# Ordering the reuse of the shared staging buffer `tbuf` between the layer-1 node stores and the layer-2 index preparation

A Trainium2 kernel in raw Bass, reviewed for correctness before it was run.

## The reference

~~~python
import numpy as np
import jax
import jax.numpy as jnp
def _softmax(x, axis=-1):
    return jax.nn.softmax(x, axis=axis)
def _gelu(x):
    return jax.nn.gelu(x, approximate=True)
def _silu(x):
    return jax.nn.silu(x)
def _sigmoid(x):
    return jax.nn.sigmoid(x)
def _layernorm(x, axis=-1, eps=1e-05):
    m = jnp.mean(x, axis=axis, keepdims=True)
    v = jnp.var(x, axis=axis, keepdims=True)
    return (x - m) / jnp.sqrt(v + eps)
def _scatter_add(tgt, idx, src, axis=0):
    return tgt.at[idx].add(src)
def _segment_sum(src, seg, n):
    return jax.ops.segment_sum(src, seg, n)
kernel_name = 'mk_gnn_preln_d4_gnn_r8_2a85a8'
def setup_inputs(seed: int=0):
    np.random.seed(seed)
    _w = jnp.asarray
    def _rec_inputs():
        import jax
        import jax.numpy as jnp
        _gk = jax.random.key(seed)
        x = -0.0005121 + 1.001 * jax.random.normal(jax.random.fold_in(_gk, 1), (12500, 32), jnp.float32)
        _s = jax.random.randint(jax.random.fold_in(_gk, 2), (100000,), 0, 12500, jnp.int32)
        _d = jax.random.randint(jax.random.fold_in(_gk, 3), (100000,), 0, 12500, jnp.int32)
        _loop = jnp.arange(12500, dtype=jnp.int32)
        src = jnp.concatenate([_s, _d, _loop])
        dst = jnp.concatenate([_d, _s, _loop])
        _o = jnp.argsort(dst, stable=True)
        src = src[_o]
        dst = dst[_o]
        edge_type_16 = jax.random.randint(jax.random.fold_in(_gk, 13), (212500,), 0, 16, jnp.int32)
        edge_type_86 = jax.random.randint(jax.random.fold_in(_gk, 14), (212500,), 0, 86, jnp.int32)
        edge_weight = jax.random.uniform(jax.random.fold_in(_gk, 15), (212500,), jnp.float32, 0.0, 1)
        edge_weight1 = jax.random.uniform(jax.random.fold_in(_gk, 16), (212500, 1), jnp.float32, 0.0, 1)
        return (x, src, dst, edge_type_16, edge_type_86, edge_weight, edge_weight1)
    x, src, dst, edge_type_16, edge_type_86, edge_weight, edge_weight1 = _rec_inputs()
    def _L0_gnn_setup():
        import jax, jax.numpy as jnp
        import numpy as np
        N = 12500
        E = 200000
        IN = 32
        OUT = 32
        R = 16
        B = 8
        key = jax.random.key(seed)
        k = jax.random.split(key, 7)
        inputs = jax.random.normal(k[0], (N, IN), jnp.float32)
        weight = jax.random.normal(k[1], (B, IN, OUT), jnp.float32) * (1.414 * (2.0 / (IN + OUT)) ** 0.5)
        w_comp = jax.random.normal(k[2], (R, B), jnp.float32) * (1.414 * (2.0 / (R + B)) ** 0.5)
        norm = jax.random.uniform(k[3], (E, 1), jnp.float32)
        src = jax.random.randint(k[4], (E,), 0, N)
        dst = jax.random.randint(k[5], (E,), 0, N)
        rel_type = jax.random.randint(k[6], (E,), 0, R)
        return {'inputs': inputs, 'weight': weight, 'w_comp': w_comp, 'norm': norm, 'src': src, 'dst': dst, 'rel_type': rel_type}
    _L0_gnn_all = _L0_gnn_setup()
    _L0_gnn_in = {k: v for k, v in _L0_gnn_all.items() if k in ('weight', 'w_comp')}
    del _L0_gnn_all
    def _L1_gnn_setup():
        import jax, jax.numpy as jnp
        import numpy as np
        N_NODES = 12500
        N_EDGES = 400000
        D_IN = 32
        D_OUT = 32
        K = 3
        key = jax.random.key(seed)
        k1, k2, k3, k4 = jax.random.split(key, 4)
        x = jax.random.normal(k1, (N_NODES, D_IN), dtype=jnp.float32)
        edge_index = jax.random.randint(k2, (2, N_EDGES), 0, N_NODES, dtype=jnp.int32)
        edge_weight = jax.random.uniform(k3, (N_EDGES,), dtype=jnp.float32)
        W = jax.random.normal(k4, (K, D_IN, D_OUT), dtype=jnp.float32) * 0.1
        b = jnp.zeros((D_OUT,), dtype=jnp.float32)
        return {'x': x, 'edge_index': edge_index, 'edge_weight': edge_weight, 'W': W, 'b': b}
    _L1_gnn_all = _L1_gnn_setup()
    _L1_gnn_in = {k: v for k, v in _L1_gnn_all.items() if k in ('W', 'b')}
    del _L1_gnn_all
    def _L2_gnn_setup():
        import jax, jax.numpy as jnp
        import numpy as np
        N_NODES = 6250
        N_EDGES = 100000
        INP_DIM = 32
        OUT_DIM = 32
        ATTN_DIM = 32
        NUM_RELS = 86
        NUM_BASES = 16
        GAMMA = 0.0
        key = jax.random.key(seed)
        ks = jax.random.split(key, 12)
        return {'h': jax.random.normal(ks[0], (N_NODES, INP_DIM), jnp.float32), 'weight': jax.random.normal(ks[1], (NUM_BASES, INP_DIM, OUT_DIM), jnp.float32), 'w_comp': jax.random.normal(ks[2], (NUM_RELS, NUM_BASES), jnp.float32), 'self_loop_weight': jax.random.normal(ks[3], (INP_DIM, OUT_DIM), jnp.float32), 'A1_w': jax.random.normal(ks[4], (ATTN_DIM, INP_DIM), jnp.float32), 'A1_b': jax.random.normal(ks[5], (ATTN_DIM,), jnp.float32), 'A2_w': jax.random.normal(ks[6], (ATTN_DIM, INP_DIM), jnp.float32), 'A2_b': jax.random.normal(ks[7], (ATTN_DIM,), jnp.float32), 'rel_emb': jax.random.normal(ks[8], (NUM_RELS, ATTN_DIM), jnp.float32), 'src': jax.random.randint(ks[9], (N_EDGES,), 0, N_NODES, jnp.int32), 'dst': jax.random.randint(ks[10], (N_EDGES,), 0, N_NODES, jnp.int32), 'etype': jax.random.randint(ks[11], (N_EDGES,), 0, NUM_RELS, jnp.int32)}
    _L2_gnn_all = _L2_gnn_setup()
    _L2_gnn_in = {k: v for k, v in _L2_gnn_all.items() if k in ('weight', 'w_comp', 'self_loop_weight', 'A1_w', 'A1_b', 'A2_w', 'A2_b', 'rel_emb')}
    del _L2_gnn_all
    def _L3_gnn_setup():
        import jax, jax.numpy as jnp
        import numpy as np
        N_NODES = 12500
        key = jax.random.key(seed)
        k1, k2, k3 = jax.random.split(key, 3)
        x = jax.random.normal(k1, (N_NODES, 32), dtype=jnp.float32)
        src = jax.random.randint(k2, (200000,), 0, N_NODES, dtype=jnp.int64)
        dst = jax.random.randint(k3, (200000,), 0, N_NODES, dtype=jnp.int64)
        return {'x': x, 'src': src, 'dst': dst}
    _L3_gnn_all = _L3_gnn_setup()
    _L3_gnn_in = {k: v for k, v in _L3_gnn_all.items() if k in ()}
    del _L3_gnn_all
    return {'x': x, 'src': src, 'dst': dst, 'edge_type_16': edge_type_16, 'edge_type_86': edge_type_86, 'edge_weight': edge_weight, 'edge_weight1': edge_weight1, 'L0_gnn_weight': _L0_gnn_in['weight'], 'L0_gnn_w_comp': _L0_gnn_in['w_comp'], 'L1_gnn_W': _L1_gnn_in['W'], 'L1_gnn_b': _L1_gnn_in['b'], 'L2_gnn_weight': _L2_gnn_in['weight'], 'L2_gnn_w_comp': _L2_gnn_in['w_comp'], 'L2_gnn_self_loop_weight': _L2_gnn_in['self_loop_weight'], 'L2_gnn_A1_w': _L2_gnn_in['A1_w'], 'L2_gnn_A1_b': _L2_gnn_in['A1_b'], 'L2_gnn_A2_w': _L2_gnn_in['A2_w'], 'L2_gnn_A2_b': _L2_gnn_in['A2_b'], 'L2_gnn_rel_emb': _L2_gnn_in['rel_emb']}
def reference(x, src, dst, edge_type_16, edge_type_86, edge_weight, edge_weight1, L0_gnn_weight, L0_gnn_w_comp, L1_gnn_W, L1_gnn_b, L2_gnn_weight, L2_gnn_w_comp, L2_gnn_self_loop_weight, L2_gnn_A1_w, L2_gnn_A1_b, L2_gnn_A2_w, L2_gnn_A2_b, L2_gnn_rel_emb):
    import jax
    import jax.numpy as jnp
    def _L0_gnn_ref(inputs, weight, w_comp, norm, src, dst, rel_type):
        import jax, jax.numpy as jnp
        import numpy as np
        N = 12500
        E = 200000
        IN = 32
        OUT = 32
        R = 16
        B = 8
        n, in_feat = inputs.shape
        num_bases, _, out_feat = weight.shape
        w = jnp.matmul(w_comp, weight.reshape(in_feat, num_bases, out_feat))
        w = w.reshape(-1, in_feat, out_feat)
        h_rel = jnp.einsum('ni,rio->nro', inputs, w)
        msg = h_rel[src, rel_type] * norm
        h = jax.ops.segment_sum(msg, dst, num_segments=n)
        return h
    def _L1_gnn_ref(x, edge_index, edge_weight, W, b):
        import jax, jax.numpy as jnp
        import numpy as np
        N_NODES = 12500
        N_EDGES = 400000
        D_IN = 32
        D_OUT = 32
        K = 3
        src, dst = (edge_index[0], edge_index[1])
        n = x.shape[0]
        deg = jax.ops.segment_sum(edge_weight, dst, num_segments=n)
        dinv = jnp.where(deg > 0, jax.lax.rsqrt(jnp.maximum(deg, 1e-12)), 0.0)
        w_hat = -dinv[dst] * edge_weight * dinv[src]
        def prop(v):
            return jax.ops.segment_sum(w_hat[:, None] * v[src], dst, num_segments=n)
        Tx0 = x
        Tx1 = prop(Tx0)
        out = Tx0 @ W[0] + Tx1 @ W[1]
        Tx2 = 2.0 * prop(Tx1) - Tx0
        out = out + Tx2 @ W[2]
        out = out + b
        return jax.nn.relu(out)
    def _L2_gnn_ref(h, weight, w_comp, self_loop_weight, A1_w, A1_b, A2_w, A2_b, rel_emb, src, dst, etype):
        import jax, jax.numpy as jnp
        import numpy as np
        N_NODES = 6250
        N_EDGES = 100000
        INP_DIM = 32
        OUT_DIM = 32
        ATTN_DIM = 32
        NUM_RELS = 86
        NUM_BASES = 16
        GAMMA = 0.0
        E = src.shape[0]
        N = h.shape[0]
        x = h[src]
        y = h[dst]
        c = w_comp[etype]
        xb = jnp.einsum('ei,bio->ebo', x, weight)
        msg = jnp.einsum('eb,ebo->eo', c, xb)
        x_hat = x @ A1_w.T + A1_b
        y_hat = y @ A2_w.T + A2_b + rel_emb[etype]
        scale = jnp.sqrt(jnp.asarray(INP_DIM, h.dtype))
        a = jnp.tanh(jax.nn.relu(jnp.sum(x_hat * y_hat, axis=-1) / scale))
        a = jnp.where(a > GAMMA, a, jnp.zeros_like(a))
        nei = jax.ops.segment_sum(a[:, None] * msg, dst, num_segments=N)
        last_e = jax.ops.segment_max(jnp.arange(E, dtype=jnp.int32), dst, num_segments=N)
        last_e = jnp.clip(last_e, 0, E - 1)
        curr = h[src[last_e]] @ self_loop_weight
        in_deg = jax.ops.segment_sum(jnp.ones((E,), h.dtype), dst, num_segments=N)
        h_new = jnp.where((in_deg > 0)[:, None], nei + curr, jnp.zeros_like(nei))
        return jax.nn.relu(h_new)
    def _L3_gnn_ref(x, src, dst):
        import jax, jax.numpy as jnp
        import numpy as np
        N_NODES = 12500
        n = x.shape[0]
        msg_sum = jax.ops.segment_sum(x[src], dst, num_segments=n)
        deg = jax.ops.segment_sum(jnp.ones_like(dst, dtype=x.dtype), dst, num_segments=n)
        return msg_sum / jnp.maximum(deg, 1.0)[:, None]
    edge_index = jnp.stack([src, dst])
    h = jnp.maximum(_layernorm(x, axis=-1), 0.0)
    x = x + _L0_gnn_ref(h, L0_gnn_weight, L0_gnn_w_comp, edge_weight1, src, dst, edge_type_16)
    h = jnp.maximum(_layernorm(x, axis=-1), 0.0)
    x = x + _L1_gnn_ref(h, edge_index, edge_weight, L1_gnn_W, L1_gnn_b)
    h = jnp.maximum(_layernorm(x, axis=-1), 0.0)
    x = x + _L2_gnn_ref(h, L2_gnn_weight, L2_gnn_w_comp, L2_gnn_self_loop_weight, L2_gnn_A1_w, L2_gnn_A1_b, L2_gnn_A2_w, L2_gnn_A2_b, L2_gnn_rel_emb, src, dst, edge_type_86)
    h = jnp.maximum(_layernorm(x, axis=-1), 0.0)
    x = x + _L3_gnn_ref(h, src, dst)
    return x
_drawn_inputs = setup_inputs
def setup_inputs(seed=0):
    import zlib
    import numpy as np
    out = dict(_drawn_inputs(seed))
    spreads = {'L1_gnn_b': (0.0, 0.1)}
    factors = {}
    for name, (base, spread) in spreads.items():
        noise = np.random.default_rng([zlib.crc32(name.encode()), seed]).standard_normal(out[name].shape)
        drawn = base * np.exp(spread * noise) if base else spread * noise
        out[name] = jnp.asarray(drawn.astype(out[name].dtype))
    for name, factor in factors.items():
        out[name] = (out[name] * factor).astype(out[name].dtype)
    return out
~~~

## The kernel before

This version failed with a data race:

~~~text
RaceCondition: Single-core race (core 0)
WRITE(tbuf) without proper synchronization with prior op READ(tbuf) that updates block1_u_stored to 16, but this WRITE only waited on block1_u_stored >= 0. The prior op is SDMA packets on HWDGE queue of SP (qSPDynamicHW) engines 0,1,2,3,4,5,6,7,8,9,10,11,12,13,14,15 (#148 on engine 0).
Prior Instruction I-195 :  SP DMACopy wait:S[block1_u_ready]>=1 out=[dt.float32@nodes1_set:[[3136, 128], [1, 448]]] in=[dt.float32@tbuf_set:[[4356, 128], [1, 448]]] queue=qSPDynamicHW mode=Copy oob_is_err=True cce_op=AluOpType.bypass single_packet=False ant_dge_precooked=True  update:S[block1_u_stored]+=16
Current Instruction I-5506 : DVE TensorScalarPtr wait:S[types86_loaded]>=48 out=[dt.int32@tbuf_set:[[4356, 128], [1, 1664]]] in=[dt.int32@idx_a_set:[[1696, 128], [1, 1664]], 1] op0=AluOpType.bitwise_and reverse0=False op1=AluOpType.bypass reverse1=False apply_transpose=False is_tensor_scalar_addr=False is_scalar_tensor_tensor=False is_tensor_tensor_scan=False negate_second_output=False 
~~~

Parts that the change does not touch are left out, as marked.

~~~python
from contextlib import ExitStack
import numpy as np
import concourse.bass as bass
from concourse import mybir
from concourse.alu_op_type import AluOpType as ALU
F32 = mybir.dt.float32
I32 = mybir.dt.int32
BF16 = mybir.dt.bfloat16
ACT = mybir.ActivationFunctionType
X_AXIS = mybir.AxisListType.X
P = 128
N = 12500
E = 212500
D = 32
R0, B0 = 16, 8
R2, B2 = 86, 16
NT = (N + P - 1) // P
NPAD = NT * P
TAIL = N - (NT - 1) * P
CH = 8
GROUP = CH * P
NG = (E + GROUP - 1) // GROUP
SLOTS = 4
STEPS = NG // SLOTS
PER_SUM = SLOTS + NG
LAST = E - (NG - 1) * GROUP
LP, LC = LAST // CH, LAST % CH
IC = (NG + SLOTS) * CH
WIN = 80
SW = NPAD + P
SHIFT = 14
SCALE = -(-(1 << SHIFT) // WIN)
MORE = (N - 1) * SCALE >> SHIFT
assert GROUP * N // E < WIN <= P and N <= 1 << SHIFT and (MORE << SHIFT) + N < 1 << 24 and (MORE + 1) * WIN <= SW
HG = NG // 2
BT = 14
NB = NT // BT
FT = 2 * STEPS
RP = R2 // 2
PAIR = 2 * (D + 1)
ROW2 = PAIR + D + 1
NARROW = D + 4
BLOCK = BT * D
HALF = [(0, 21), (21, 22)]
WB_DMAS = 11
BUILD = [(0, 0, 7), (0, 7, 7), (0, 14, 7), (1, 21, 7), (1, 28, 7), (1, 35, 7), (1, 42, 1)]
NBUILD = len(BUILD)
BANKS = 4
HALF_DONE = [3, NBUILD]
EPS = 1e-5
FAR = -1.0e6
def gnn_kernel(nc, x, src, dst, et16, et86, ew, ew1, w0, comp0, w1, b1, w2, comp2, selfw,
               a1w, a1b, a2w, a2b, rel, out):
    def scratch(name, shape, dt=F32):
        return nc.dram_tensor(name, shape, dt, kind="Internal").ap()
# ... lines 56 to 61 left out
    with ctx:
        def sb(name, shape, dt=F32):
            return ctx.enter_context(nc.sbuf_tensor(name, shape, dt))
        def sem(name):
            return ctx.enter_context(nc.semaphore(name))
# ... lines 67 to 79 left out
        X = sb("X", [P, NT * D])
        H = sb("H", [P, FT * D])
        O = sb("O", [P, FT * D])
# ... lines 83 to 108 left out
        cent, sq = blocks[4:7], blocks[7:9]
        ubuf = [[O[:, BLOCK * j:BLOCK * (j + 1)] for j in range(NB)], blocks[0:NB]]
        t0buf = tbuf[:, 0, 0:2 * R0 * D].rearrange("p (a n) -> p a n", a=2)
        stat = sb("stat", [P, 3, 4, BT])
# ... lines 113 to 167 left out
        ps_wide = ctx.enter_context(nc.psum_tensor("ps_wide", [P, 4, 512], F32))
        ps_agg = ctx.enter_context(nc.psum_tensor("ps_agg", [P, 512], F32))
        ps_t = ctx.enter_context(nc.psum_tensor("ps_t", [P, 512], F32))
        ps_z = ctx.enter_context(nc.psum_tensor("ps_z", [P, 512], F32))
        ps_h = ctx.enter_context(nc.psum_tensor("ps_h", [P, 512], F32))
# ... lines 173 to 218 left out
        s_z = sem("tile_z_product")
        blk = [{n: sem(f"block{e}_{n}") for n in ("turned", "read", "u_ready", "u_stored")} for e in range(5)]
        s_cent = [sem(f"centred_{n}") for n in range(4)]
        s_sq = [sem(f"squared_{n}") for n in range(4)]
# ... lines 223 to 238 left out
        WIDTH = [D, D, D, ROW2, D]
        INTO = [narrow, narrow, narrow, gbuf, narrow]
        CHN = [D + 2, D, D, 2 * D, D]
        ROW0 = [0, 0, D, 0, 0]
        IDX = [idx_a, idx_h, idx_h, idx_a, idx_h]
        TABLE = [table0, nodes[0], nodes[1], table2, nodes[3]]
# ... lines 245 to 271 left out
        def _(sp):
# ... lines 273 to 340 left out
            def store_nodes(e, to, of):
                view = nodes[to].rearrange("(p t) c -> p (t c)", p=P)
                for i in range(NB):
                    sp.wait_ge(blk[e]["u_ready"], i + 1)
                    sp.dma_start(view[:, i * BLOCK:(i + 1) * BLOCK], of(i)).then_inc(blk[e]["u_stored"], 16)
            store_nodes(0, 0, lambda i: ubuf[0][i])
            sp.wait_ge(sums[0]["all_added"], 1)
            edge_array(idx_a, et86, s_et86)
            store_nodes(1, 1, lambda i: ubuf[1][i])
            with sp.Fori(0, NB) as i:
                with sp.Fori(0, BT) as j:
                    t = i * BT + j
                    for h in range(2):
# ... lines 354 to 357 left out
                        sp.dma_start(view[:, r0 * ROW2:(r0 + n) * ROW2], tbuf[:, h, 0:n * ROW2]).then_inc(s_t2[h], 16)
                sp.wait_ge(blk[2]["u_ready"], i * BT + BT)
                sp.dma_start(nodes[2].rearrange("(p t) c -> p (t c)", p=P)[:, bass.ds(i * (BT * D), BT * D)],
                             cols(H, i, D)).then_inc(blk[2]["u_stored"], 16)
            store_nodes(3, 3, lambda i: cols(H, i, D))
            for i in range(NB):
                sp.wait_ge(blk[4]["u_ready"], i + 1)
                t0, t1 = i * BT, min((i + 1) * BT, NT - 1)
                sp.dma_start(out[t0 * P:t1 * P, :].rearrange("(t p) c -> p t c", p=P), X3[:, t0:t1, :]).then_inc(s_out, 16)
            sp.dma_start(out[(NT - 1) * P:N, :], X3[0:TAIL, NT - 1, :]).then_inc(s_out, 16)
            sp.wait_ge(s_out, 16 * (NB + 1))
        @block.gpsimd
        def _(pool):
# ... lines 371 to 395 left out
            with pool.If(unsorted > 0):
# ... lines 397 to 401 left out
                gather_last()
            pool.wait_ge(blk[0]["u_stored"], 16 * NB)
            gather_rows(1)
            pool.wait_ge(blk[1]["u_stored"], 16 * NB)
            gather_rows(2)
            pool.wait_ge(blk[2]["u_stored"], 16 * NB)
            for h in range(2):
                pool.wait_ge(s_t2[h], 16 * NT)
            gather_rows(3)
            pool.wait_ge(blk[3]["u_stored"], 16 * NB)
            gather_rows(4)
        @block.scalar
        def _(act):
# ... lines 415 to 428 left out
            def norm_blocks(n, width):
                for i in range(NB + 1):
                    if i < NB:
                        square(n, i)
                    if i > 0:
# ... lines 434 to 504 left out
            def table_rows(t):
                act.wait_ge(tile[2]["made"], t + 1)
                act.wait_ge(blk[2]["u_ready"], t + 1)
                nc.scalar.copy(big[64:64 + D + 1, bass.ds(t * P, P)], ps_t[0:D + 1, 0:P])
                for r, (h, r0, n) in enumerate(BUILD):
# ... lines 510 to 540 left out
        def _(pe):
# ... lines 542 to 618 left out
            def attend():
                q = sums[3]
                count = pe.alloc_register("pe_more")
                pe.reg_mov(count, 0)
                pe.wait_ge(q["onehot_ready"], 1)
                turn_onehots(onehots3[0])
                pe.wait_ge(attn["y_window"], 1)
                turn_y(attn["turned"])
                pe.wait_ge(attn["laid_out"], 1)
                pick_y(0, attn["y_own"])
                with pe.Fori(0, STEPS) as i:
                    for k in range(SLOTS):
                        g, b = i * SLOTS + k, k % 2
                        pe.wait_ge(q["onehot_ready"], g + 2)
                        carry_wait(pe)
                        turn_onehots(onehots3[(k + 1) % SLOTS])
                        pe.wait_ge(attn["y_window"], g + 2)
                        carry_wait(pe)
                        turn_y(attn["turned"])
                        pe.wait_ge(attn["messages"], g + 1)
                        add_messages(k, q["sums_ready"])
                        pe.wait_ge(attn["laid_out"], g + 2)
                        carry_wait(pe)
                        pick_y(1 - b, attn["y_own"])
                        windows = bounds_of_group(pe, g)[1]
                        with pe.If(windows > 0):
                            with pe.Fori(0, windows) as w:
                                pe.reg_add(count, count, 1)
                                n = pe.snap(count)
                                pe.wait_ge(more["onehot_ready"], n)
                                carry_wait(pe)
                                turn_onehots(onehots3[k])
                                pe.wait_ge(more["y_window"], n)
                                carry_wait(pe)
                                turn_y(more["turned"])
                                pe.wait_ge(more["laid_out"], n)
                                carry_wait(pe)
                                pick_y(b, more["y_own"])
                                pe.wait_ge(more["messages"], n)
                                add_messages(k, more["sums_ready"])
            def turn_blocks(e):
                s, c = blk[e], CHN[e]
                pe.wait_ge(sums[e]["all_added"], 1)
                for i in range(NB):
                    if i > 1:
                        pe.wait_ge(s["u_ready" if e == 1 else "read"], i - 1)
                    for k in range(BT):
                        t = i * BT + k
                        sums_of_tile = big[0:c, t * P:(t + 1) * P]
                        if e == 3:
                            last = nc.tensor.matmul(turned[i % 2][:, k, 0:D], sums_of_tile, unit_self[:, :], start=True, stop=True)
                        else:
                            last = nc.tensor.transpose(turned[i % 2][:, k, 0:c], sums_of_tile, ident[0:c, 0:c])
                    last.then_inc(s["turned"], 1)
            for f in range(2):
                pe.sem_inc(tile[f]["h_turned"], 1)
                pe.sem_inc(tile[f]["made"], 1)
            pe.wait_ge(s_wa, 48)
            w0v = w0_s[:, :].rearrange("b (r a o) -> b a r o", a=2, o=D)
            for a in range(2):
                last = nc.tensor.matmul(ps_z[0:D, :].rearrange("p (r o) -> p r o", o=D), comp0_s[:, a, :], w0v[:, a, :, :],
                                        start=(a == 0), stop=(a == 1))
            last.then_inc(s_w0p, 1)
            pe.wait_ge(s_const, 1)
            pe.wait_ge(s_w0c, 1)
            for i in first_then_loop(pe, NT // 2):
                for j in range(2):
                    turn_tile(0, 2 * i + j)
                    if not isinstance(i, int):
                        pe.wait_ge(tile[0]["copied"], 2 * i + j - 1)
                    nc.tensor.matmul(ps_wide[:, j, :], ht[0:D, :], w0f[:, :], start=True, stop=True).then_inc(tile[0]["made"], 1)
            pe.wait_ge(s_flagp, 1)
            nc.tensor.matmul(ps_agg[0:1, 0:1], flag[:, :], ones[:, 0:1], start=True, stop=True).then_inc(s_flags, 1)
            pe.wait_ge(s_wb, 16 * WB_DMAS)
            pe.wait_ge(tile[0]["copied"], NT)
            for r, o0 in enumerate(range(0, D, 5)):
                if r >= 2:
                    pe.wait_ge(s_w2c, r - 1)
                for o in range(o0, min(o0 + 5, D)):
                    last = nc.tensor.matmul(ps_wide[0:D, r % 2, (o - o0) * R2:(o - o0 + 1) * R2], w2_s[:, :, o],
                                            comp2_s[:, :], start=True, stop=True)
                last.then_inc(s_w2p, 1)
            nc.tensor.matmul(ps_z[0:D + 1, 0:R2], a1[:, :], relt[:, :], start=True, stop=True).then_inc(s_w2p, 1)
            nc.tensor.matmul(ps_t[0:D + 1, 0:D + 1], a2[:, :], a1[:, :], start=True, stop=True).then_inc(s_w2p, 1)
            pe.wait_ge(s_meta_r, 32)
            sum_edges(0)
            turn_blocks(0)
            sum_edges(1)
            turn_blocks(1)
            sum_edges(2)
            table_products(NT - 1)
            attend()
            turn_blocks(3)
            sum_edges(4)
            turn_blocks(4)
        @block.vector
        def _(dve):
            V = nc.vector
            def centre(n, i):
                xb, cb, st = by_tile(cols(X, i, D)), by_tile(cent[i % 3]), stat[:, i % 3, :, :]
                V.tensor_reduce(st[:, 0, :], xb, X_AXIS, ALU.add)
                dve.drain()
                V.tensor_scalar(st[:, 0, :], st[:, 0, :], 1.0 / D, None, ALU.mult)
                dve.drain()
                V.tensor_tensor(cb, xb, over(st[:, 0, :], D), ALU.subtract).then_inc(s_cent[n], 1)
            def vary(n, i):
                st = stat[:, i % 3, :, :]
                dve.wait_ge(s_sq[n], i + 1)
                V.tensor_reduce(st[:, 1, :], by_tile(sq[i % 2]), X_AXIS, ALU.add)
                dve.drain()
                V.tensor_scalar(st[:, 1, :], st[:, 1, :], 1.0 / D, EPS, ALU.mult, ALU.add).then_inc(s_var[n], 1)
            def rescale(n, i, width):
                st = stat[:, i % 3, :, :]
                dve.wait_ge(s_std[n], i + 1)
                V.reciprocal(st[:, 1:1 + width, :], st[:, 1:1 + width, :])
                dve.drain()
                return V.scalar_tensor_tensor(by_tile(cols(H, i, D)), by_tile(cent[i % 3]), 0.0, over(st[:, 1, :], D),
                                              ALU.max, ALU.mult)
            def normalise(n, width, before, after):
                for i in range(NB + 2):
                    if i < NB:
                        before(i)
                        centre(n, i)
                    if 0 < i <= NB:
                        vary(n, i - 1)
                    if i > 1:
                        after(i - 2, rescale(n, i - 2, width))
                dve.drain()
            more_windows = dve.alloc_register("dve_more_windows")
            dve.reg_mov(more_windows, 0)
            at = dve.alloc_register("dve_at")
            def sum_edges(s):
                q, base = sums[s], (s - (s > 3)) * NG
                dve.sem_inc(s_free, SLOTS)
                if s != 2:
                    V.memset(big[0:2 * D, 0:SW], 0.0)
                dve.drain()
                compare(onehots[0], drel[:, 0:CH])
                r0, r1 = ROW0[s], ROW0[s] + CHN[s]
                dve.drain()
                if s == 2:
                    pick_pairs()
                    done = dve.alloc_register("dve_tiles")
                    dve.reg_mov(done, 0)
                with dve.Fori(0, STEPS) as i:
                    for k in range(SLOTS):
                        g, b = i * SLOTS + k, k % 2
                        dve.wait_ge(q["gathered"][k], (i + 1) * (16 * CH))
                        rows = narrow[:, k, :, 0:D]
                        if s < 3:
                            by = ew1_s if s == 0 else ew_s
                            V.tensor_tensor(rows, rows, by[:, bass.ds(g * CH, CH)].unsqueeze(2).to_broadcast([P, CH, D]), ALU.mult)
                        if s == 0:
                            V.tensor_copy(narrow[:, k, :, D], ew_s[:, bass.ds(g * CH, CH)])
                        if s < 3:
                            dve.drain()
                        else:
                            carry_wait(dve)
                        dve.sem_inc(s_ready, 1)
                        compare(onehots[1 - b], drel[:, bass.ds(g * CH + CH, CH)])
                        start, windows = bounds_of_group(dve, g)
                        if s == 2:
                            now = whole_after(dve, g)
                        dve.wait_ge(s_summed, base + g + 1)
                        into = big[r0:r1, bass.ds(start, WIN)]
                        V.tensor_tensor(into, into, ps_agg[r0:r1, 0:WIN], ALU.add)
                        with dve.If(windows > 0):
                            dve.reg_mov(at, start)
                            V.tensor_copy(cur[:, :], drel[:, bass.ds(g * CH, CH)])
                            with dve.Fori(0, windows) as w:
                                dve.reg_add(more_windows, more_windows, 1)
                                dve.reg_add(at, at, WIN)
                                n = dve.snap(more_windows)
                                a = dve.snap(at, min_val=0, max_val=NPAD)
                                dve.drain()
                                V.tensor_scalar(cur[:, :], cur[:, :], float(-WIN), None, ALU.add)
                                dve.drain()
                                compare(onehots[b], cur[:, :]).then_inc(s_more_ready, 1)
                                dve.wait_ge(s_more_summed, n)
                                into = big[r0:r1, bass.ds(a, WIN)]
                                V.tensor_tensor(into, into, ps_agg[r0:r1, 0:WIN], ALU.add)
                        dve.drain()
                        dve.sem_inc(s_free, 1)
                        if s == 2:
                            each_whole_tile(dve, now, done, tile_norm)
                    if s == 1:
                        for j in range(2):
                            t = 2 * i + j
                            dve.wait_ge(tile[1]["made"], t + 2)
                            V.tensor_copy(O[:, bass.ds(t * D, D)], ps_z[:, 0:D]).then_inc(tile[1]["copied"], 1)
                dve.drain()
                if s > 0:
                    dve.sem_inc(q["all_added"], 1)
            def pick_pairs():
                dve.wait_ge(s_et86, 48)
                odd = tbuf[:, 0, 0:NG * CH].bitcast(I32)
                V.tensor_scalar(odd, idx_a[:, 0:NG * CH], 1, None, ALU.bitwise_and)
                V.tensor_scalar(idx_a[:, :], idx_a[:, :], 1, None, ALU.arith_shift_right)
                dve.drain()
                V.tensor_copy(bit[:, :], odd)
                V.scalar_tensor_tensor(idx_a[:, :], src_i, float(RP), idx_a[:, :], ALU.mult, ALU.add)
                dve.drain()
                V.memset(tbuf[:, :, :].rearrange("p a (r c) -> p a r c", c=ROW2)[:, :, :, ROW2 - 1], 1.0)
                dve.drain()
                dve.sem_inc(s_idx2, 1)
            def tile_norm(t):
                xt, dt = X[:, bass.ds(t * D, D)], dinv[:, bass.ds(t, 1)].to_broadcast([P, D])
                dve.drain()
                dve.sem_inc(s_final, 1)
                dve.wait_ge(s_z, t + 1)
                V.scalar_tensor_tensor(tsq[:, :], ps_z[:, 0:D], -1.0, dt, ALU.mult, ALU.mult)
                dve.drain()
                V.tensor_tensor(tsq[:, :], tsq[:, :], O[:, bass.ds(t * D, D)], ALU.add)
                dve.drain()
                V.scalar_tensor_tensor(xt, tsq[:, :], 0.0, xt, ALU.max, ALU.add)
                dve.drain()
                V.tensor_reduce(tmean[:, :], xt, X_AXIS, ALU.add)
                dve.drain()
                V.scalar_tensor_tensor(tcent[:, :], tmean[:, :].to_broadcast([P, D]), -1.0 / D, xt, ALU.mult, ALU.add)
                dve.drain()
                V.tensor_tensor(tsq[:, :], tcent[:, :], tcent[:, :], ALU.mult)
                dve.drain()
                V.tensor_reduce(tdev[:, :], tsq[:, :], X_AXIS, ALU.add)
                dve.drain()
                V.tensor_scalar(tdev[:, :], tdev[:, :], 1.0 / D, EPS, ALU.mult, ALU.add).then_inc(s_var[2], 1)
                dve.wait_ge(s_std[2], t + 1)
                V.reciprocal(tdev[:, :], tdev[:, :])
                dve.drain()
                for to, done in ((hst[:, :], tile[2]["h_staged"]), (H[:, bass.ds(t * D, D)], blk[2]["u_ready"])):
                    V.scalar_tensor_tensor(to, tcent[:, :], 0.0, tdev[:, :].to_broadcast([P, D]), ALU.max,
                                           ALU.mult).then_inc(done, 1)
            def compare(rows, targets):
                return V.tensor_tensor(rows[:, :, :], iota[:, 0:WIN].unsqueeze(1).to_broadcast([P, CH, WIN]),
                                       targets.unsqueeze(2).to_broadcast([P, CH, WIN]), ALU.is_equal)
            def weigh(k, g, n, m):
                pairs = gbuf[:, k, :, 0:PAIR].rearrange("p c (a d) -> p c a d", a=2)
                V.tensor_tensor(msg[:, :, D:2 * D], gbuf[:, k, :, PAIR:PAIR + D],
                                lastf[:, bass.ds(g * CH, CH)].unsqueeze(2).to_broadcast([P, CH, D]), ALU.mult)
                V.tensor_tensor(parts[:, :, D + 1:D + 3], pairs[:, :, :, D], pick[:, :, :], ALU.mult)
                dve.wait_ge(m["y_own"], n)
                V.tensor_tensor(parts[:, :, 0:D + 1], y_own[k % 2], gbuf[:, k, :, PAIR:ROW2], ALU.mult)
                dve.drain()
                V.tensor_reduce(raw[:, :], parts[:, :, :], X_AXIS, ALU.add)
                dve.drain()
                V.tensor_scalar(score[:, :], raw[:, :], float(1.0 / np.sqrt(D)), 0.0, ALU.mult, ALU.max).then_inc(m["scores"], 1)
                dve.wait_ge(m["tanh"], n)
                V.scalar_tensor_tensor(att2[:, :], att[:, :], 0.0, att[:, :], ALU.is_gt, ALU.mult)
                dve.drain()
                V.tensor_tensor(att_p[:, :, :], pick[:, :, :], att2[:, :].unsqueeze(2).to_broadcast([P, CH, 2]), ALU.mult)
                dve.drain()
                V.tensor_tensor(msg2[:, :, :, :], pairs[:, :, :, 0:D],
                                att_p[:, :, :].unsqueeze(3).to_broadcast([P, CH, 2, D]), ALU.mult)
                dve.drain()
                V.tensor_tensor(msg[:, :, 0:D], msg2[:, :, 0, :], msg2[:, :, 1, :], ALU.add).then_inc(m["messages"], 1)
            def choose(g):
                b = bit[:, bass.ds(g * CH, CH)]
                V.tensor_copy(pick[:, :, 1], b)
                V.tensor_scalar(pick[:, :, 0], b, -1.0, 1.0, ALU.mult, ALU.add)
                dve.drain()
            def attend():
                q = sums[3]
                dve.sem_inc(s_free, SLOTS)
                V.memset(big[0:2 * D, 0:SW], 0.0)
                for h in range(2):
                    dve.wait_ge(s_t2[h], 16 * NT)
                dve.drain()
                for k in range(2):
                    compare(onehots3[k], drel[:, k * CH:(k + 1) * CH]).then_inc(q["onehot_ready"], 1)
                count = dve.alloc_register("dve_more")
                dve.reg_mov(count, 0)
                with dve.Fori(0, STEPS) as i:
                    for k in range(SLOTS):
                        g = i * SLOTS + k
                        choose(g)
                        dve.wait_ge(q["gathered"][k], (i + 1) * (16 * CH))
                        weigh(k, g, g + 1, attn)
                        compare(onehots3[(k + 2) % SLOTS], drel[:, bass.ds(g * CH + 2 * CH, CH)]).then_inc(q["onehot_ready"], 1)
                        start, windows = bounds_of_group(dve, g)
                        dve.wait_ge(q["sums_ready"], g + 1)
                        into = big[0:2 * D, bass.ds(start, WIN)]
                        V.tensor_tensor(into, into, ps_agg[0:2 * D, 0:WIN], ALU.add)
                        with dve.If(windows > 0):
                            dve.reg_mov(at, start)
                            V.tensor_copy(cur[:, :], drel[:, bass.ds(g * CH, CH)])
                            with dve.Fori(0, windows) as w:
                                dve.reg_add(count, count, 1)
                                dve.reg_add(at, at, WIN)
                                n = dve.snap(count)
                                a = dve.snap(at, min_val=0, max_val=NPAD)
                                dve.drain()
                                V.tensor_scalar(cur[:, :], cur[:, :], float(-WIN), None, ALU.add)
                                dve.drain()
                                compare(onehots3[k], cur[:, :]).then_inc(more["onehot_ready"], 1)
                                weigh(k, g, n, more)
                                dve.wait_ge(more["sums_ready"], n)
                                into = big[0:2 * D, bass.ds(a, WIN)]
                                V.tensor_tensor(into, into, ps_agg[0:2 * D, 0:WIN], ALU.add)
                        dve.drain()
                        dve.sem_inc(s_free, 1)
                dve.drain()
                dve.sem_inc(q["all_added"], 1)
            V.memset(X[:, (NT - 1) * D:NT * D], 0.0)
            V.memset(comp0_s[:, :, :], 0.0)
            for t in (src_i, idx_a):
                V.memset(t[:, (NG - 1) * CH:IC], 0)
            V.memset(dst_i[:, (NG - 1) * CH:NG * CH], int(FAR))
            V.memset(nxt_i[:, (NG - 1) * CH:NG * CH], int(-2 * FAR))
            for t in (ew_s, ew1_s):
                V.memset(t[:, (NG - 1) * CH:NG * CH], 0.0)
            dve.drain()
            dve.sem_inc(s_pad, 1)
            V.memset(H[:, NT * D:FT * D], 0.0)
            V.memset(O[:, NT * D:FT * D], 0.0)
            V.memset(big[:, NPAD:SW], 0.0)
            V.memset(drel[:, NG * CH:(NG + 2) * CH], FAR)
            V.memset(meta[:, NG:NG + 1], 0)
            V.memset(w2f[D:D + 1, :, 0:D], 0.0)
            V.memset(ht[D:D + 1, :], 1.0)
            V.memset(ones[:, :], 1.0)
            V.memset(narrow[:, :, :, D + 1], 1.0)
            V.memset(stat[:, :, :, :], 1.0)
            dve.wait_ge(s_iota, 1)
            V.tensor_copy(iota[:, :], iota_i[:, :])
            V.tensor_copy(pcol[:, :], pcol_i[:, :])
            dve.drain()
            V.tensor_scalar(ident[:, :], iota[:, :], pcol[:, 0:1], None, ALU.is_equal).then_inc(s_const, 1)
            dve.wait_ge(s_x, 32)
            dve.drain()
            normalise(0, 1, lambda i: None, lambda i, op: None)
            dve.sem_inc(tile[0]["h_ready"], 1)
            dve.wait_ge(s_rows, 48)
            V.tensor_reduce(mm_f[:, :, 0], drow_i, X_AXIS, ALU.min)
            V.tensor_reduce(mm_f[:, :, 1], drow_i, X_AXIS, ALU.max)
            dve.drain()
            V.tensor_tensor(mm_w[:, :], mm_f[:, :, 1], mm_f[:, :, 0], ALU.subtract)
            dve.drain()
            V.tensor_scalar(mm_w[:, :], mm_w[:, :], float(SCALE), None, ALU.mult)
            dve.drain()
            V.tensor_scalar(mm_w[:, :], mm_w[:, :], SHIFT, None, ALU.arith_shift_right)
            dve.drain()
            V.scalar_tensor_tensor(mm_i[:, :], mm_w[:, :], float(1 << SHIFT), mm_f[:, :, 0], ALU.mult, ALU.add).then_inc(s_mm, 1)
            dve.wait_ge(s_src, 48)
            V.tensor_scalar(tmp_i, src_i, P - 1, None, ALU.bitwise_and)
            V.tensor_scalar(idx_h[:, :], src_i, 7, None, ALU.arith_shift_right)
            dve.drain()
            V.scalar_tensor_tensor(idx_h[:, :], tmp_i, float(NT), idx_h[:, :], ALU.mult, ALU.add)
            dve.wait_ge(s_et16, 48)
            V.scalar_tensor_tensor(idx_a[:, :], src_i, float(R0), idx_a[:, :], ALU.mult, ALU.add)
            dve.drain()
            dve.sem_inc(s_idx, 1)
            for i in first_then_loop(dve, NT // 2):
                for j in range(2):
                    dve.wait_ge(tile[0]["made"], 2 * i + j + 2)
                    if not isinstance(i, int):
                        dve.wait_ge(s_t0[j], i * 16)
                    V.tensor_copy(t0buf[:, j, :], ps_wide[:, j, :]).then_inc(tile[0]["copied"], 1)
            dve.wait_ge(s_dst, 96)
            V.tensor_copy(dst_f, dst_i)
            V.tensor_copy(nxt_f, nxt_i)
            dve.drain()
            V.tensor_tensor(tmp_f, dst_f, nxt_f, ALU.is_gt)
            dve.drain()
            V.tensor_reduce(flag[:, :], tmp_f, X_AXIS, ALU.add).then_inc(s_flagp, 1)
            dve.drain()
            V.tensor_tensor(lastf[:, :], dst_f, nxt_f, ALU.not_equal)
            dve.wait_ge(s_meta_r, 32)
            V.tensor_scalar(bounds_b, bounds_b, (1 << SHIFT) - 1, None, ALU.bitwise_and)
            V.tensor_scalar(least_i, meta[:, 0:NG], (1 << SHIFT) - 1, None, ALU.bitwise_and)
            dve.drain()
            V.tensor_tensor(drel[:, 0:NG * CH].rearrange("p (g c) -> p g c", c=CH), dst_f.rearrange("p (g c) -> p g c", c=CH),
                            bounds_b.unsqueeze(2).to_broadcast([P, NG, CH]),
                            ALU.subtract)
            V.memset(least[0][:, NG:NG + 1], float(NT * P))
            V.tensor_copy(least[0][:, 0:NG], least_i)
            step, j = 1, 0
            while step <= NG:
                dve.drain()
                V.tensor_tensor(least[1 - j][:, 0:NG + 1 - step], least[j][:, 0:NG + 1 - step], least[j][:, step:NG + 1], ALU.min)
                V.tensor_copy(least[1 - j][:, NG + 1 - step:NG + 1], least[j][:, NG + 1 - step:NG + 1])
                step, j = 2 * step, 1 - j
            dve.drain()
            V.tensor_copy(whole[:, :], least[j][:, :])
            dve.drain()
            V.tensor_scalar(whole[:, :], whole[:, :], 7, None, ALU.arith_shift_right)
            dve.wait_ge(s_flags, 1)
            V.tensor_scalar(flag_i[:, :], ps_agg[0:1, 0:1], 0.0, None, ALU.is_gt).then_inc(s_flag, 1)
            for r, o0 in enumerate(range(0, D, 5)):
                n = min(5, D - o0)
                dve.wait_ge(s_w2p, r + 1)
                V.tensor_copy(w2f[0:D, :, o0:o0 + n],
                              ps_wide[0:D, r % 2, 0:n * R2].rearrange("p (o r) -> p r o", r=R2)).then_inc(s_w2c, 1)
# ... lines 1010 to 1065 left out
            def add_sums(i):
                xb, tb, st = by_tile(cols(X, i, D)), turned[i % 2], stat[:, i % 3, :, :]
                dve.wait_ge(blk[0]["turned"], i + 1)
                V.tensor_tensor(xb, xb, tb[:, :, 0:D], ALU.add)
                V.tensor_scalar(st[:, 2, :], tb[:, :, D], 1e-12, None, ALU.max)
                V.tensor_scalar(st[:, 3, :], tb[:, :, D], 0.0, None, ALU.is_gt)
                V.tensor_copy(cols(deg, i, 1), tb[:, :, D + 1]).then_inc(blk[0]["read"], 1)
                dve.drain()
            def scale_sources(i, op):
                st, db = stat[:, i % 3, :, :], cols(dinv, i, 1)
                V.tensor_tensor(db, st[:, 2, :], st[:, 3, :], ALU.mult)
                dve.drain()
                V.tensor_tensor(by_tile(ubuf[0][i]), by_tile(cols(H, i, D)), over(db, D), ALU.mult).then_inc(blk[0]["u_ready"], 1)
                V.scalar_tensor_tensor(cols(dneg, i, 1), db, -1.0, db, ALU.mult, ALU.mult)
            normalise(1, 2, add_sums, scale_sources)
            dve.sem_inc(tile[1]["h_ready"], 1)
            sum_edges(1)
            for i in range(NB):
                dve.wait_ge(blk[1]["turned"], i + 1)
                V.tensor_tensor(by_tile(ubuf[1][i]), turned[i % 2][:, :, 0:D], over(cols(dneg, i, 1), D),
                                ALU.mult).then_inc(blk[1]["u_ready"], 1)
            sum_edges(2)
            attend()
            def add_messages(i):
                xb = by_tile(cols(X, i, D))
                dve.wait_ge(blk[3]["turned"], i + 1)
                V.scalar_tensor_tensor(xb, turned[i % 2][:, :, 0:D], 0.0, xb, ALU.max, ALU.add).then_inc(blk[3]["read"], 1)
                dve.drain()
            normalise(3, 1, add_messages, lambda i, op: op.then_inc(blk[3]["u_ready"], 1))
            V.tensor_scalar(mask[:, :], deg[:, :], 1.0, None, ALU.max)
            dve.drain()
            V.reciprocal(mask[:, :], mask[:, :])
            dve.drain()
            sum_edges(4)
            for i in range(NB):
                xb, yb = by_tile(cols(X, i, D)), by_tile(sq[i % 2])
                dve.wait_ge(blk[4]["turned"], i + 1)
                V.tensor_tensor(yb, turned[i % 2][:, :, 0:D], over(cols(mask, i, 1), D), ALU.mult).then_inc(blk[4]["read"], 1)
                dve.drain()
                V.tensor_tensor(xb, xb, yb, ALU.add).then_inc(blk[4]["u_ready"], 1)
INS = ["x", "src", "dst", "edge_type_16", "edge_type_86", "edge_weight", "edge_weight1", "L0_gnn_weight",
       "L0_gnn_w_comp", "L1_gnn_W", "L1_gnn_b", "L2_gnn_weight", "L2_gnn_w_comp", "L2_gnn_self_loop_weight",
       "L2_gnn_A1_w", "L2_gnn_A1_b", "L2_gnn_A2_w", "L2_gnn_A2_b", "L2_gnn_rel_emb"]
def kernel(**inputs):
# ... lines 1110 to 1113 left out
    for name in INS:
        a = np.ascontiguousarray(inputs[name])
        arrays[f"in_{name}"] = a
        args.append(nc.dram_tensor(f"in_{name}", a.shape, mybir.dt.from_np(a.dtype), kind="ExternalInput").ap())
    out = nc.dram_tensor("out", (N, D), F32, kind="ExternalOutput").ap()
# ... lines 1119 to 1122 left out
~~~

## The change

The buffer `tbuf` serves in turn as staging for table 0, as normalisation scratch, as the seven blocks of scaled layer-1 sums that SP stores to `nodes[1]`, and as the build area of the layer-2 relation table. At the start of the second propagation, `pick_pairs` uses it as integer scratch for the parity of the edge types and then presets the constant-one column of each table row. The change makes the Vector engine wait until all seven `nodes[1]` stores have completed before `pick_pairs` writes the buffer.

~~~diff
--- before.py
+++ after.py
@@ -810,8 +810,9 @@
                 if s > 0:
                     dve.sem_inc(q["all_added"], 1)
             def pick_pairs():
                 dve.wait_ge(s_et86, 48)
+                dve.wait_ge(blk[1]["u_stored"], 16 * NB)
                 odd = tbuf[:, 0, 0:NG * CH].bitcast(I32)
                 V.tensor_scalar(odd, idx_a[:, 0:NG * CH], 1, None, ALU.bitwise_and)
                 V.tensor_scalar(idx_a[:, :], idx_a[:, :], 1, None, ALU.arith_shift_right)
                 dve.drain()
~~~

## The check

The check is the build for the chip, then a run in the instruction-level simulator with its race detector on. The run must end, and the outputs must be finite and agree with the reference within bounds. The ways it can end:

A. it passes
B. a data race: two accesses to the same memory (SBUF, PSUM or DRAM) that nothing orders, a PSUM bank conflict among them
C. a semaphore race: a wait that different increments can meet, or an increment or clear that is not ordered with a wait and can change what the wait sees
D. deadlock or hang: instructions wait on each other for ever, whether the build finds the cycle, the simulator stops, or the run times out
E. NaN or inf turns up in an output or on the way
F. wrong values: finite, but they differ from the reference by more than the check allows
G. a read of memory that was never written or still holds another tile's data, or an access out of bounds
H. the build refuses the kernel: no space, an operand or instruction that the hardware rules do not allow, or a check of the builder such as low-precision accumulation
I. the chip stops the program with an error

## The review, before the run

**The reported race.** SP reads `tbuf` in `store_nodes(1, 1, lambda i: ubuf[1][i])`, with `ubuf[1] = blocks[0:NB]`. DVE then writes `odd = tbuf[:, 0, 0:NG * CH]`. NT = 98 and BT = 14, so NB = 7. The blocks are 448 floats each, which puts the stores on floats 0 to 3135 of a 4356-float row. `odd` covers 0 to 1663. The later ones memset touches every 99th float of the whole row, so it meets all seven blocks and all seven stores must be finished.

**Count.** Each of the seven stores does `.then_inc(blk[e]["u_stored"], 16)`, giving 112. The wait is `16 * NB` = 112, the full total. The Trainium skill's "DMA: Bandwidth & Descriptors" warns that a partial count on a semaphore shared by transfers in flight proves nothing. Here only the total is awaited, and no other visible increment touches this semaphore. Pool already waits for the same value before `gather_rows(2)`.

**Deadlock.** SP reaches `store_nodes(1)` after `sums[0]["all_added"]` and the et86 load. It needs `blk[1]["u_ready"]` 1 to 7, and DVE gives these in the loop before `sum_edges(2)`. Those need `blk[1]["turned"]`. PE needs only `sums[1]["all_added"]` and `u_ready` i - 1 for them. Nothing that DVE does after the new wait feeds the stores, so there is no cycle. SP enters its table loop only after issuing the stores.

**Two waits in a row.** `s_et86` then `u_stored` before one instruction is a pattern already used on DVE, as with `tile[0]["made"]` followed by `s_t0`.

**Other users of `tbuf` afterwards.**
- ACT builds table rows after `act.wait_ge(blk[2]["u_ready"], t + 1)`. DVE increments that in `tile_norm`, behind the new wait and the drains of `pick_pairs`, so ACT inherits the order.
- SP reads the halves, and `s_t2[h]` reaches 16 * 98 = 1568. DVE waits for both halves in `attend`, before `normalise(3)` reuses `cent` and `sq`.
- ACT's accesses to `cent` and `sq` in `normalise(1)` end before DVE passes `s_sq` and `s_std`.
- Table 0 staging shares floats 0 to 1023. The earlier run passed DVE's writes of `ubuf[1]` over it.

**Inside `pick_pairs`.** The parity write is drained before `bit` copies it. That copy is drained before the memset, and the memset before `s_idx2`. The Trainium skill's "VectorE: DVE Perf Modes" requires more than program order for a same-engine read after write, and the drains give it. The in-place shift of `idx_a` follows the parity read in order. Indices stay near 12500 * 43 = 537500, exact in fp32. The ones view is legal: 2178 / 99 = 22 rows per half.

**Other reuse.**
- `ubuf[0]` lies in `O`, rewritten in `sum_edges(1)` only after a gather that Pool issues behind `blk[0]["u_stored"]`. The earlier run got past this, so the detector follows transitive order.
- `H` is stored to `nodes[2]` before `gather_rows(3)`, and DVE waits for those gathers before `normalise(3)` rewrites `H`.
- `big`: the first propagation of layer 1 uses rows 0–31, the second rows 32–63, and the ACT copy starts at row 64. The later memsets follow the matching `turned` or `s_z` waits.
- One-hots and `ps_agg`: DVE waits for `s_summed` before reusing a one-hot buffer, and drains before the next `s_ready`.

**Numerics.** The wait changes no arithmetic and no shape. The ones column is still set before any table row is built, and nothing visible overwrites it.

**Least trust.** The earlier run stopped at `pick_pairs`, so that run exercised nothing from there on. The PE side of the per-tile products, the reuse of `hst`, and the ACT table build with its PSUM banks lie in omitted lines. A second race there cannot be excluded by reading. The visible waits for these phases are consistent.

Chances: A 0.77, B 0.10, C 0.01, D 0.03, E 0.01, F 0.04, G 0.02, H 0.01, I 0.01.

Forecast: A

## The result

The version failed with a data race.

~~~text
RaceCondition: Single-core race (core 0)
WRITE(idx_a) without proper synchronization with prior op READ(idx_a) which is DVE instruction #1890, but this WRITE is only synchronized with DVE instructions through #1889.
Prior Instruction I-5507 : DVE TensorScalarPtr wait:S[block1_u_stored]>=112 out=[dt.int32@tbuf_set:[[4356, 128], [1, 1664]]] in=[dt.int32@idx_a_set:[[1696, 128], [1, 1664]], 1] op0=AluOpType.bitwise_and reverse0=False op1=AluOpType.bypass reverse1=False apply_transpose=False is_tensor_scalar_addr=False is_scalar_tensor_tensor=False is_tensor_tensor_scan=False negate_second_output=False 
Current Instruction I-5508 : DVE TensorScalarPtr out=[dt.int32@idx_a_set:[[1696, 128], [1, 1696]]] in=[dt.int32@idx_a_set:[[1696, 128], [1, 1696]], 1] op0=AluOpType.arith_shift_right reverse0=False op1=AluOpType.bypass reverse1=False apply_transpose=False is_tensor_scalar_addr=False is_scalar_tensor_tensor=False is_tensor_tensor_scan=False negate_second_output=False 
~~~

## The repair

A later version passed the same check. Against the failing version:

~~~diff
--- before.py
+++ after.py
@@ -808,18 +808,19 @@
                             V.tensor_copy(O[:, bass.ds(t * D, D)], ps_z[:, 0:D]).then_inc(tile[1]["copied"], 1)
                 dve.drain()
                 if s > 0:
                     dve.sem_inc(q["all_added"], 1)
             def pick_pairs():
                 dve.wait_ge(s_et86, 48)
                 dve.wait_ge(blk[1]["u_stored"], 16 * NB)
                 odd = tbuf[:, 0, 0:NG * CH].bitcast(I32)
                 V.tensor_scalar(odd, idx_a[:, 0:NG * CH], 1, None, ALU.bitwise_and)
+                dve.drain()
                 V.tensor_scalar(idx_a[:, :], idx_a[:, :], 1, None, ALU.arith_shift_right)
                 dve.drain()
                 V.tensor_copy(bit[:, :], odd)
                 V.scalar_tensor_tensor(idx_a[:, :], src_i, float(RP), idx_a[:, :], ALU.mult, ALU.add)
                 dve.drain()
                 V.memset(tbuf[:, :, :].rearrange("p a (r c) -> p a r c", c=ROW2)[:, :, :, ROW2 - 1], 1.0)
                 dve.drain()
                 dve.sem_inc(s_idx2, 1)
             def tile_norm(t):
~~~

## Why

**The fault.** It lies in two adjacent Vector instructions in `pick_pairs`:

- `V.tensor_scalar(odd, idx_a[:, 0:NG * CH], 1, None, ALU.bitwise_and)` reads `idx_a` and writes `tbuf`.
- `V.tensor_scalar(idx_a[:, :], idx_a[:, :], 1, None, ALU.arith_shift_right)` overwrites `idx_a` in place.

No `dve.drain()` and no semaphore wait stands between them. This is a write after read on one engine.

**The overlap.** NG is 212500 / 1024 rounded up, which is 208, so the first instruction reads `NG * CH` = 1664 columns. IC is (208 + 4) * 8 = 1696, so the second writes 1696 columns. Every column that the first reads is overwritten by the second, on all 128 partitions. Both counts appear in the message as `[1, 1664]` and `[1, 1696]`.

**How the message comes about.** In `sum_edges(2)` the Vector engine runs `compare(onehots[0], drel[:, 0:CH])`, then `dve.drain()`, then calls `pick_pairs()`. That drain covers the Vector instructions before it. The parity read comes next and is the tool's #1890. The shift follows it directly, so it is "only synchronized with DVE instructions through #1889", one short of what it needs. The two `wait_ge` calls do not help. They stand before the parity read and concern semaphores raised by transfers, so they say nothing about that read having finished.

**Why it appears now.** Both lines were already in the version before. There the detector stopped earlier, at the write to `tbuf` by the first instruction. The new wait cured that race. The message shows the parity instruction carrying `wait:S[block1_u_stored]>=112`, and the run got past it. The very next Vector instruction then exposed the second race.

**The repair.** One `dve.drain()` is added between the two instructions, and nothing else differs from the failing version. The shift can no longer start before the parity read has finished. This orders the two accesses rather than hiding them from the check, and that version passed. The wait on `blk[1]["u_stored"]` stays and belongs to the earlier race. The older drain after the shift is still needed, because `V.scalar_tensor_tensor(idx_a[:, :], src_i, float(RP), idx_a[:, :], ALU.mult, ALU.add)` reads the shifted values.

**What is not settled.** The detector stopped the run at the shift, so no run shows whether the parity values would have been wrong. Which instruction is #1889 is not printed. The pass of the repaired version shows that the phases after `pick_pairs` needed no further change for this check.

## On a chip

Harm on a chip is possible but not shown. By the model in the Trainium skill's page "VectorE: DVE Perf Modes", the shift would not be held, since both instructions start at partition 0 and take an immediate, so it may start before the parity read has finished. That page's measurements are of stale reads after writes, not of a write overtaking an earlier read; if it did overtake, some parity bits could be wrong with no error raised.

## The review in hindsight

The step that went wrong is "The in-place shift of `idx_a` follows the parity read in order." It took program order on one engine as enough for a write after a read. In the sentence just before, the review had said that a read after a write on the same engine needs more than program order. It did not ask whether the opposite direction needs it too.

The same function held the answer. `V.tensor_copy(bit[:, :], odd)` reads `tbuf`, and the later `V.memset(tbuf...)` overwrites parts of it. The `dve.drain()` between that copy and the memset is what orders this write after read. The parity read and the shift form the same kind of pair with no drain. Listing reads and writes of `idx_a` between drains would have shown it.

The review also noted that the earlier run "exercised nothing from there on", yet gave its least trust to omitted lines. The first untested instruction was the shift, directly below the line where that run stopped. Its reading of the new wait was right: the count of 112, the absence of a cycle and the ordering against the stores all held.

## What to carry to other kernels

A run here stopped at the one conflict it reported, so after curing it, examine the very next instructions, which that run did not reach. Between each pair of drains on one engine, list what every instruction reads and writes, and check write after read as well as read after write; a wait on a semaphore whose increment does not follow from the earlier instruction's completion, such as one raised by a transfer that did not wait for that instruction, does not divide the list. An in-place update of a buffer right after another Vector instruction that reads part of it, as here, needs a drain, or a wait from which the earlier instruction's completion follows, between the two to pass this detector.
